# A change to a kernel

A Trainium2 kernel in Tile. Each change is traced through the code before it is run; then its result is given, and at the end why.

## The inputs

From the reference program:

~~~python
kernel_name = 'mk_adj_resnorm_d4_adj_512_239d31'
~~~

The reference program's inputs, by name, type and shape:

~~~text
x: float32 [3327, 512]
adj: int32 [3327, 3327]
L0_gnn_W: float32 [8, 512, 64]
L0_gnn_a1: float32 [8, 64]
L0_gnn_a2: float32 [8, 64]
L1_gnn_W_self: float32 [512, 512]
L1_gnn_b_self: float32 [512]
L1_gnn_W_nb: float32 [512, 512]
L1_gnn_b_nb: float32 [512]
L1_gnn_W_comb: float32 [1024, 512]
L1_gnn_b_comb: float32 [512]
L2_gnn_W_nb: float32 [512, 512]
L2_gnn_b_nb: float32 [512]
L2_gnn_W_line: float32 [512, 512]
L2_gnn_b_line: float32 [512]
L3_gnn_W: float32 [4, 128, 128]
L3_gnn_a: float32 [4, 256]
~~~

## The kernel

This version passes the check below. Parts that the changes do not touch are left out, as marked.

~~~python
from contextlib import ExitStack
import concourse.bass as bass
import concourse.tile as tile
from concourse import mybir
from concourse.masks import make_identity
from concourse._compat import with_exitstack
F32 = mybir.dt.float32
BF16 = mybir.dt.bfloat16
I32 = mybir.dt.int32
I8 = mybir.dt.int8
U16 = mybir.dt.uint16
U32 = mybir.dt.uint32
# ... lines 13 to 17 left out
DRAM = bass.MemoryType.DRAM
P = 128
# ... lines 20 to 46 left out
):
    nc = tc.nc
    N, D = x.shape
    NB = (N + P - 1) // P
    NP = NB * P
    LAST = N - (NB - 1) * P
# ... lines 53 to 55 left out
    const = ctx.enter_context(tc.tile_pool(name="const", bufs=1))
    dram = ctx.enter_context(tc.tile_pool(name="dram", bufs=1, space=DRAM))
# ... lines 58 to 71 left out
    if LAST < P:
        nc.gpsimd.affine_select(out=valid, in_=valid, compare_op=ALU.is_ge, fill=0.0,
                                base=LAST - 1, pattern=[[0, 1]], channel_multiplier=-1)
# ... lines 75 to 102 left out
    def layernorm_store(fin, y, b, dst):
        st = fin.tile([P, 6], F32, name="st")
        nc.vector.bn_stats(st, y)
        mv = fin.tile([P, 2], F32, name="mv")
        nc.vector.bn_aggr(mv, st)
        rs = fin.tile([P, 1], F32, name="rs")
# ... lines 109 to 118 left out
        for c0 in range(0, n, P):
# ... lines 120 to 125 left out
    def gat(lname, src, dst, H, OUT, load_weights, first):
        FUSED = OUT < P
        M = OUT + 1 if FUSED else OUT
        HM = H * M
        with ExitStack() as lay:
            keep = lay.enter_context(tc.tile_pool(name=lname + "keep", bufs=1))
# ... lines 132 to 142 left out
            with tc.tile_pool(name=lname + "pw", bufs=1) as wp, \
                    tc.tile_pool(name=lname + "px", bufs=3) as xp, \
                    tc.tile_pool(name=lname + "pp", bufs=2, space=PSUM) as ps:
# ... lines 146 to 152 left out
                for b in range(NB):
                    xb = xp.tile([P, D], F32, name="xb")
# ... lines 155 to 158 left out
                    xt = xp.tile([P, DC, P], F32, name="xt")
# ... lines 160 to 177 left out
            with ExitStack() as pa:
                one = pa.enter_context(tc.tile_pool(name=lname + "a1", bufs=1))
                two = pa.enter_context(tc.tile_pool(name=lname + "a2", bufs=2))
# ... lines 181 to 184 left out
                for b in range(NB):
# ... lines 186 to 188 left out
                    if first:
# ... lines 190 to 194 left out
                        near = one.tile([P, NP], BF16, name="near")
                        nc.vector.tensor_scalar(near, cum, KEEP, 2.0, ALU.is_le, ALU.add)
                        code = two.tile([P, NP], BF16, name="code")
# ... lines 198 to 215 left out
            with tc.tile_pool(name=lname + "s", bufs=2) as sp, \
                    tc.tile_pool(name=lname + "sp", bufs=2, space=PSUM) as ps:
# ... lines 218 to 231 left out
            with ExitStack() as pm:
                one = pm.enter_context(tc.tile_pool(name=lname + "m1", bufs=1))
                two = pm.enter_context(tc.tile_pool(name=lname + "m2", bufs=2))
                tp = pm.enter_context(tc.tile_pool(name=lname + "mt", bufs=4))
                fin = pm.enter_context(tc.tile_pool(name=lname + "mf", bufs=2))
# ... lines 237 to 242 left out
                with tc.tile_pool(name=lname + "cp", bufs=1, space=PSUM) as ps:
# ... lines 244 to 251 left out
                G = 512 // M
                for b0, nb in chunks(7):
                    W = nb * P
# ... lines 255 to 260 left out
                    for h in range(H):
# ... lines 262 to 265 left out
                        acc = ps.tile([P, 2, 512], F32, name="acc")
                        if not FUSED:
                            den = ps.tile([1, 2, 512], F32, name="den", bufs=1)
                        for j in range(NB):
                            t = tp.tile([P, 7 * P], F32, name="t")
                            tw = t[:, :W]
                            t3 = tw.rearrange("p (b i) -> p b i", i=P)
                            nc.scalar.activation(tw, ur[:, 1, :W], AF.Identity, bias=af2[:, h, j:j + 1])
                            nc.vector.scalar_tensor_tensor(tw, ur[:, 0, :W], f[:, H + h, j:j + 1], tw,
                                                           ALU.add, ALU.max)
                            nc.vector.scalar_tensor_tensor(t3, cc[:, :nb, j, :], BIG, t3, ALU.mult, ALU.min)
                            nc.scalar.activation(tw, tw, AF.Exp)
                            for s in range(2):
                                nc.tensor.matmul(acc[:M, s, :hw], wh[:, j, h * M:(h + 1) * M],
# ... lines 280 to 284 left out
                        for s in range(2):
                            nc.tensor.matmul(acc[:M, s, :hw], colsum[:, h * M:(h + 1) * M],
                                             empty[:, s * hw:(s + 1) * hw], start=False, stop=True)
                        ot = two.tile([P, 7 * P], F32, name="ot")
                        nc.scalar.copy(ot[:M, :W].rearrange("p (s i) -> p s i", s=2), acc[:M, :, :hw])
                        rden = two.tile([P, 7, 1], F32, name="rden")
                        if not FUSED:
# ... lines 292 to 295 left out
                            nc.scalar.copy(dr[:, :W].rearrange("p (s i) -> p s i", s=2), den[:, :, :hw])
# ... lines 297 to 299 left out
                            nc.vector.reciprocal(rden[:, :nb], pd[:, :nb])
                        for q0 in range(0, nb, G):
                            n = min(G, nb - q0)
                            pt = ps.tile([P, G, M], F32, name="pt", tag="tr")
# ... lines 304 to 306 left out
                            if FUSED:
                                nc.vector.reciprocal(rden[:, q0:q0 + n], pt[:, :n, OUT:M])
                            nc.vector.tensor_mul(hb[:, q0:q0 + n, h, :], pt[:, :n, :OUT],
                                                 rden[:, q0:q0 + n].to_broadcast([P, n, OUT]))
                    for q in range(nb):
                        xb = fin.tile([P, D], F32, name="xb")
                        load_block(xb, src, b0 + q)
                        hq = hb[:, q].rearrange("p h o -> p (h o)")
                        e = fin.tile([P, D], F32, name="e")
                        nc.vector.tensor_scalar(e, hq, 0.0, None, ALU.min)
                        nc.scalar.activation(e, e, AF.Exp)
                        nc.vector.tensor_scalar(hq, hq, 0.0, None, ALU.max)
                        nc.vector.scalar_tensor_tensor(e, e, -1.0, hq, ALU.add, ALU.add)
                        nc.vector.tensor_add(e, e, xb)
                        layernorm_store(fin, e, b0 + q, dst)
    def aggregate(lname, src, dst, edge, rrow, load_weights, dense):
        with ExitStack() as lay:
            one = lay.enter_context(tc.tile_pool(name=lname + "1", bufs=1))
            two = lay.enter_context(tc.tile_pool(name=lname + "2", bufs=2))
            three = lay.enter_context(tc.tile_pool(name=lname + "3", bufs=3))
            fin = lay.enter_context(tc.tile_pool(name=lname + "f", bufs=2))
            pa = lay.enter_context(tc.tile_pool(name=lname + "pa", bufs=1, space=PSUM))
            ps = lay.enter_context(tc.tile_pool(name=lname + "ps", bufs=2, space=PSUM))
# ... lines 330 to 333 left out
            for b0, nb in chunks(4):
                W = nb * P
# ... lines 336 to 339 left out
                acc = pa.tile([P, DC, 512], F32, name="acc")
                for j in range(NB):
# ... lines 342 to 344 left out
                    for c in range(DC):
                        nc.tensor.matmul(acc[:, c, :W], xr[:, j, c * P:(c + 1) * P], mw,
                                         start=j == 0, stop=j == NB - 1)
                at = two.tile([P, DC, 4 * P], F32, name="at")
                for c in range(DC):
                    nc.vector.tensor_mul(at[:, c, :W], acc[:, c, :W], rr[:, :W])
                xt = two.tile([P, DC, 4 * P], F32, name="xt")
                for c in range(DC):
# ... lines 353 to 355 left out
                    nc.scalar.copy(xt[:, c, :W], pt[:, :W])
                dense(one, fin, ps, weights, b0, nb, at, xt, xr, dst)
    def transposed_weight(one, two, ps, src, name):
        wt = one.tile([P, DC, D], F32, name=name)
        raw = two.tile([P, DC, D], F32, name="raw", bufs=1)
        nc.sync.dma_start(raw, src.rearrange("(c p) d -> p c d", p=P))
        for c in range(DC):
# ... lines 363 to 365 left out
            nc.scalar.copy(wt[:, c, :], pt)
        return wt
    def l0_weights(wp, xp):
        H, _, OUT = l0_w.shape
        w = wp.tile([P, DC, H, OUT], F32, name="w")
        for c in range(DC):
            nc.sync.dma_start(w[:, c], l0_w[:, c * P:(c + 1) * P, :].rearrange("h p o -> p h o"))
        a = wp.tile([P, 2, H, OUT], F32, name="a")
# ... lines 374 to 393 left out
    def l1_dense(one, fin, ps, weights, b0, nb, at, xt, xr, dst):
        ws, wn, wc, bc, bs = weights
        W = nb * P
        comb = one.tile([P, 2 * DC, 4 * P], F32, name="comb")
        for s, (w, v) in enumerate(((ws, xt), (wn, at))):
            for o in range(DC):
# ... lines 400 to 403 left out
                nc.scalar.activation(comb[:, s * DC + o, :W], pt[:, :W], AF.Identity, bias=bs[:, s, o:o + 1])
        for q in range(nb):
            po = ps.tile([P, D], F32, name="po")
            for c in range(2 * DC):
                nc.tensor.matmul(po, comb[:, c, q * P:(q + 1) * P], wc[:, c, :],
                                 start=c == 0, stop=c == 2 * DC - 1)
            y = fin.tile([P, D], F32, name="e")
            nc.vector.tensor_add(y, po, bc)
            nc.vector.scalar_tensor_tensor(y, y, 0.0, xr[:, b0 + q, :], ALU.max, ALU.add)
            layernorm_store(fin, y, b0 + q, dst)
# ... lines 414 to 416 left out
    def l2_weights(one, two, ps):
        wn = transposed_weight(one, two, ps, l2_w_nb, "wn")
        wl = transposed_weight(one, two, ps, l2_w_line, "wl")
        bn = one.tile([P, D], F32, name="bn")
        nc.sync.dma_start(bn, row(l2_b_nb, D))
        bl = one.tile([P, D], F32, name="bl")
        nc.sync.dma_start(bl, row(l2_b_line, D))
        return wn, wl, bn, bl
    def l2_dense(one, fin, ps, weights, b0, nb, at, xt, xr, dst):
        wn, wl, bn, bl = weights
        for q in range(nb):
            z = []
            for name, w, bias, v in (("xj", wn, bn, at), ("xi", wl, bl, xt)):
                po = ps.tile([P, D], F32, name="po")
                for c in range(DC):
                    nc.tensor.matmul(po, v[:, c, q * P:(q + 1) * P], w[:, c, :],
                                     start=c == 0, stop=c == DC - 1)
                zz = fin.tile([P, D], F32, name=name)
                nc.vector.tensor_add(zz, po, bias)
                nc.vector.scalar_tensor_tensor(zz, zz, SAGE_ALPHA, zz, ALU.mult, ALU.max)
                z.append(zz)
            y = fin.tile([P, D], F32, name="e")
            nc.vector.scalar_tensor_tensor(y, z[0], nonempty[:, b0 + q:b0 + q + 1], z[1], ALU.mult, ALU.add)
            nc.vector.tensor_add(y, y, xr[:, b0 + q, :])
            layernorm_store(fin, y, b0 + q, dst)
    aggregate("l2", xs_d[1], xs_d[2], l2_edge, 2, l2_weights, l2_dense)
    def l3_weights(wp, xp):
        H, K, OUT = l3_w.shape
        Q = OUT // 4
        raw = wp.tile([P, H, 4, Q], F32, name="raw")
        nc.sync.dma_start(raw.rearrange("p h s q -> p h (s q)"), l3_w.rearrange("h p o -> p h o"))
        neg = wp.tile([P, H, 4, Q], F32, name="neg")
        nc.vector.tensor_scalar(neg, raw, -1.0, None, ALU.mult)
        w = wp.tile([P, DC, H, OUT], F32, name="w")
        r, i, j, k = range(4)
        table = (((raw, r), (raw, i), (raw, j), (raw, k)),
# ... lines 453 to 455 left out
        for c in range(4):
            for s in range(4):
                part, at = table[c][s]
                nc.vector.tensor_copy(w[:, c, :, s * Q:(s + 1) * Q], part[:, :, at, :])
        a = wp.tile([P, 2, H, OUT], F32, name="a")
        for s in range(2):
            nc.sync.dma_start(a[:, s], bass.AP(tensor=l3_a.tensor, offset=l3_a.offset + s * OUT,
                                               ap=[[0, P], [2 * OUT, H], [1, OUT]]))
        return w, a
    gat("l3", xs_d[2], out, l3_w.shape[0], l3_w.shape[2], l3_weights, False)
HEAVY = ((0, 9, 14, 120, 9, 3), (9, 18, 14, 120, 9, 3), (18, 27, 14, 120, 9, 3))
CAPS = (0, 19, 15, 13, 11, 10, 10, 9, 9, 8, 8, 7, 7, 7, 7, 7, 6, 6, 6, 6, 6, 6, 6, 6, 5, 5)
SLOTS = (0, 48, 40, 40, 32, 32, 32, 32, 32) + (24,) * 17
# ... lines 469 to 480 stand in the diff
class Banks:
    def __init__(self, rest, **pools):
        self.rest, self.pools = rest, pools
    def tile(self, *args, **kw):
        return self.pools.get(kw.get("tag", kw["name"]), self.rest).tile(*args, **kw)
class Stages:
    def __init__(self):
        self.live = []
    def add(self, stages):
        self.live.append(stages)
    def step(self):
        for stages in list(self.live):
            if next(stages, self) is self:
                self.live.remove(stages)
    def drain(self, between=lambda: None):
        while self.live:
            self.step()
            between()
@with_exitstack
def sparse_path(ctx, tc, flag_i, x, adj, l0_w, l0_a1, l0_a2, l1_w_self, l1_b_self, l1_w_nb, l1_b_nb,
                l1_w_comb, l1_b_comb, l2_w_nb, l2_b_nb, l2_w_line, l2_b_line, l3_w, l3_a, out):
    nc = tc.nc
    N, D = x.shape
    NB = (N + P - 1) // P
    NP = NB * P
    LAST = N - (NB - 1) * P
# ... lines 507 to 513 stand in the diff
        return lay.enter_context(tc.tile_pool(name=name, bufs=bufs, reuse_waits="tile", **kw))
    const = pool_in(ctx, "s_const")
    dram = ctx.enter_context(tc.tile_pool(name="s_dram", bufs=1, space=DRAM))
    keep = pool_in(ctx, "s_keep")
    lists = []
    for b in range(NB):
        parts = HEAVY if b == 0 else ((0, SEGMENTS[b], CAPS[b], SLOTS[b], SEGMENTS[b], 1),)
        total = parts[-1][1]
        lists.append([])
        for q, (s0, s1, L, K, n, rounds) in enumerate(parts):
            cuts = [int(NP * ((s0 + (s1 - s0) * s / n) / total) ** 2) // 2 * 2 for s in range(n + 1)]
# ... lines 525 to 531 stand in the diff
    chunks_of = [sum(l.L for l in ls) for ls in lists]
    cnt = keep.tile([P, NL], F32, name="cnt")
    dgs = keep.tile([P, NL], F32, name="dgs")
    starts = keep.tile([P, NL], F32, name="starts")
    half = keep.tile([P, 2, NB], F32, name="half")
    deg = keep.tile([P, NB], F32, name="deg")
# ... lines 538 to 545 stand in the diff
    ident = const.tile([P, P], F32, name="s_ident")
# ... lines 547 to 555 stand in the diff
    nc.gpsimd.memset(mhalf, -0.5)
    phalf = const.tile([P, 1], F32, name="s_phalf")
    nc.gpsimd.memset(phalf, 0.5)
    before = const.tile([P, P], F32, name="before")
    nc.gpsimd.affine_select(out=before, in_=ones, compare_op=ALU.is_gt, fill=0.0,
                            base=0, pattern=[[1, P]], channel_multiplier=-1)
    middle = const.tile([P, P], F32, name="middle")
    nc.vector.scalar_tensor_tensor(middle, ident, -0.5, before, ALU.mult, ALU.subtract)
    step = const.tile([P, P], F32, name="step")
    nc.vector.tensor_copy(step, ident)
    nc.vector.tensor_sub(step[:, 1:], ident[:, 1:], ident[:, :P - 1])
    valid = const.tile([P, 1], F32, name="s_valid")
    nc.gpsimd.memset(valid, 1.0)
    nc.gpsimd.affine_select(out=valid, in_=valid, compare_op=ALU.is_ge, fill=0.0,
                            base=LAST - 1, pattern=[[0, 1]], channel_multiplier=-1)
    dls = [const.tile([P, KMAX + 3], F32, name=f"dl{k}") for k in range(2)]
    for dl in dls:
        nc.gpsimd.memset(dl[:, 0:1], 1.0)
    H0, _, OUT0 = l0_w.shape
# ... lines 575 to 584 stand in the diff
    def store(dst_d, b, t, shift=0):
        for p0, p1 in rows_of(b):
            nc.sync.dma_start(dst_d[shift + b * P + p0:shift + b * P + p1, :], t[p0:p1])
    def load(t, src_d, b):
        if b == NB - 1:
            nc.gpsimd.memset(t[96:P, :], 0.0)
        for p0, p1 in rows_of(b):
            nc.sync.dma_start(t[p0:p1], src_d[b * P + p0:b * P + p1, :])
    def transposed(pool, ps, src):
        pt = ps.tile([P, DC, P], F32, name="pt", tag="tr")
        for c in range(DC):
            nc.tensor.transpose(pt[:, c, :], src[:, c * P:(c + 1) * P], ident)
        xt = pool.tile([P, DC, P], F32, name="xt")
        nc.scalar.copy(xt, pt)
        return xt
    def times(ps, xt, w):
        po = ps.tile([P, D], F32, name="po")
        for c in range(DC):
            nc.tensor.matmul(po, xt[:, c, :], w[:, c], start=c == 0, stop=c == DC - 1)
        return po
    def moments(fin, y):
        st = fin.tile([P, 6], F32, name="st")
# ... lines 607 to 616 stand in the diff
        abs_ = [[big.tile([P, HW], I32, name=f"ab{k}{s}") for s in range(2)] for k in range(1)]
        for ab in abs_:
            nc.gpsimd.memset(ab[1][:, HW - 1:], 0)
        def fetch(b):
            ab = abs_[b % len(abs_)]
            for s in range(2):
# ... lines 623 to 628 left out
        def masks(b, ab):
            ms = []
            for s in range(2):
                m = big.tile([P, HW], BF16, name="m", bufs=2)
                nc.scalar.activation(m, ab[s], AF.Sign, accum_out=half[:, s, b:b + 1])
                ms.append(m)
# ... lines 635 to 637 left out
        for b in range(NB):
            ab = fetch(b + 1) if b + 1 < NB else None
            val = big.tile([P, NP], U16, name="val")
            for s in range(2):
                nc.vector.tensor_mul(val[:, s * HW:(s + 1) * HW], ms[s], code[:, s * HW:(s + 1) * HW])
            many = len(lists[b]) > 1
            if many:
                nc.vector.tensor_add(deg[:, b:b + 1], half[:, 0, b:b + 1], half[:, 1, b:b + 1])
                lone = mid.tile([P, 1], F32, name="lone")
                nc.vector.tensor_scalar(lone, deg[:, b:b + 1], 0.0, None, ALU.is_equal)
            seen = None
            for q, l in enumerate(lists[b]):
                L, K, cuts, rounds, a = l.L, l.K, l.cuts, l.rounds, l.at
                E = 1 if l.near is None else 2
                dg = dgs[:, a:a + 1]
                start = starts[:, a:a + 1]
                if not many:
                    nc.vector.tensor_scalar(dg, half[:, 0, b:b + 1], half[:, 1, b:b + 1], 1.0, ALU.add, ALU.max)
                n = (len(cuts) - 1) * rounds
                cand = mid.tile([P, n, 8], F32, name="cand")
                for s in range(len(cuts) - 1):
# ... lines 659 to 664 left out
                    if s == (len(cuts) - 1) // 2:
                        if q == 0 and ab is not None:
# ... lines 667 to 669 left out
                sl = mid.tile([P, K + E], F32, name="sl")
# ... lines 671 to 677 left out
                nc.vector.tensor_scalar(some, slots, 0.0, None, ALU.is_gt, ALU.add, accum_out=cnt[:, a:a + 1])
                if not many:
                    nc.vector.tensor_scalar(slots[:, 0:1], slots[:, 0:1], 1.0, None, ALU.max)
                elif q == 0:
                    nc.vector.tensor_tensor(slots[:, 0:1], slots[:, 0:1], lone, ALU.max)
                    nc.vector.tensor_tensor(dg, lone, cnt[:, a:a + 1], ALU.max)
# ... lines 684 to 688 left out
                nc.scalar.copy(start, p1[:, 0:1])
                nc.scalar.copy(sl[:, 0:1], p1[:, 0:1])
                nc.scalar.activation(l.nmid, p1[:, 1:2], AF.Identity, bias=phalf)
                nc.scalar.mul(l.reach, dg, 0.5)
                yield None
                if l.near is not None:
                    upto = mid.tile([P, 1], F32, name="upto", bufs=2)
                    if seen is None:
# ... lines 697 to 702 left out
                nc.tensor.matmul(p2[:, :K + E], step, sl, start=True, stop=True)
                dl = dls[a % 2]
                nc.scalar.copy(dl[:, 1:1 + K + E], p2[:, :K + E])
                W = K + E + 1
                G = min(SPAN, 512 // W)
                for c0 in range(0, L, G):
                    g = min(G, L - c0)
                    u = mid.tile([P, g * P], F32, name="u")
                    nc.vector.tensor_scalar(u, place[:, c0 * P:(c0 + g) * P], start, None, ALU.is_ge)
                    yield None
                    pv = ps.tile([P, 512], F32, name="pv", tag="po")
# ... lines 714 to 717 left out
                    nc.scalar.copy(vc[:, :g * W], pv[:, :g * W])
# ... lines 719 to 721 left out
                    nc.vector.tensor_sub(off[:, :, 0], pos[:, c0:c0 + g], v[:, :, 1])
# ... lines 723 to 726 left out
                    with nc.allow_low_precision(reason="whole numbers below 4096"):
                        nc.vector.tensor_reduce(l.idx[:, c0:c0 + g], eq, AX.X, ALU.add)
                    nc.vector.scalar_tensor_tensor(l.dst[:, c0:c0 + g], l.idx[:, c0:c0 + g], 0.0, v[:, :, 0],
                                                   ALU.is_gt, ALU.mult)
                    if l.near is not None:
                        nc.vector.tensor_sub(off[:, :, 0], pos[:, c0:c0 + g], v[:, :, 2])
                        nc.vector.scalar_tensor_tensor(l.near[:, c0:c0 + g], off[:, :, 0], -KEEP,
                                                       l.dst[:, c0:c0 + g], ALU.is_ge, ALU.mult)
            yield b
    def groups():
        for b in range(NB):
            at = 0
            for l in lists[b]:
                n = -(-l.L // GROUP)
                c0 = 0
                for k in range(n):
                    g = l.L // n + (k < l.L % n)
# ... lines 744 to 758 stand in the diff
    class Gat:
        def __init__(self, name, table, H, OUT, w, wa, k):
# ... lines 761 to 766 stand in the diff
            for c in range(DC):
                nc.tensor.matmul(pf, xt[:, c, :], self.wa[:, c, :], start=c == 0, stop=c == DC - 1)
            return pw, pf
        def write(self, b, pool, pw, pf, pmean):
            H, OUT = self.H, self.OUT
            tb = pool.tile([P, H, self.M], F32, name="tg")
            nc.scalar.copy(tb[:, :, :OUT], pw.rearrange("p (h o) -> p h o", h=H))
            nc.vector.tensor_copy(self.fall[:, :2 * H, b], pf)
            nc.vector.tensor_copy(tb[:, :, OUT], pf[:, H:])
            nc.vector.tensor_scalar(tb[:, :, OUT + 1], pf[:, H:], GAT_ALPHA, None, ALU.mult)
            nc.vector.tensor_scalar(self.fall[:, 2 * H:, b], pf[:, H:], -1.0, None, ALU.mult)
            store(self.table, b, tb.rearrange("p h m -> p (h m)"), 2)
            nc.tensor.matmul(pmean, valid if b == NB - 1 else ones[:, 0:1], tb[:, :, :OUT],
                             start=b == 0, stop=b == NB - 1)
        def finish(self, pool, ps, pmean):
            H, OUT = self.H, self.OUT
# ... lines 783 to 785 left out
            nc.vector.tensor_reduce(mx, self.fall[:, H:, :], AX.X, ALU.max)
# ... lines 787 to 791 left out
            nc.vector.tensor_scalar(dg, ident[:2 * H, :2 * H], mc, None, ALU.mult)
# ... lines 793 to 797 left out
            nc.vector.tensor_scalar(mean[:, :, OUT + 1], bc[0:1, :H], GAT_ALPHA, None, ALU.mult)
            for r in range(2):
                nc.sync.dma_start(self.table[r:r + 1, :], mean.rearrange("p h m -> p (h m)"))
            f1 = self.fall[:, :H, :]
            sh = pool.tile([P, H, NB], F32, name="sh")
            nc.vector.tensor_tensor(sh, f1, bc[:, :H, None].to_broadcast([P, H, NB]), ALU.add)
            nc.vector.scalar_tensor_tensor(sh, sh, GAT_ALPHA, sh, ALU.mult, ALU.max)
            u = self.fall[:, H:2 * H, :]
# ... lines 806 to 811 stand in the diff
            nc.vector.tensor_reduce(mxs, sp, AX.X, ALU.max)
            nc.vector.tensor_scalar(spread[:, self.k:self.k + 1], mxs, RANGE, None, ALU.is_gt)
        def group(self, item, pools, accs, done):
            b, l, c0, g, at = item
            gp, sp, pacc, pone = pools
# ... lines 817 to 830 stand in the diff
            nc.vector.tensor_tensor(sc[:, :g], pe[:, :g], Gh[:, :, :, OUT:].rearrange("p c h s -> p c s h"), ALU.add)
            nc.vector.tensor_tensor(sc[:, :g, 0], sc[:, :g, 0], sc[:, :g, 1], ALU.max)
            w = pone.tile([P, GROUP, H], F32, name="w")
            nc.scalar.activation(w[:, :g], sc[:, :g, 0], AF.Exp)
            nc.scalar.activation(Gh[:, :, :, OUT], sc[:, :g, 0], AF.Exp)
            yield
            Gc = G[:, :g, :].rearrange("p c (h m) -> p (c h) m", m=M)
            nc.vector.tensor_mul(Gc[:, :, :OUT], Gc[:, :, :OUT],
                                 w[:, :g].rearrange("p c (h o) -> p (c h) o", o=1).to_broadcast([P, g * H, OUT]))
            if at == 0:
                accs[b] = [pacc.tile([P, hh, M], F32, name="acc") for s in range(2)]
            for c in range(g):
                for s in range(2):
                    nc.tensor.matmul(accs[b][s], S[:, c, :], G[:, c, s * hh * M:(s + 1) * hh * M],
                                     start=at + c == 0, stop=at + c == chunks_of[b] - 1)
            if at + g == chunks_of[b]:
                done(b, accs.pop(b))
        def summed(self, fin, acc, xb):
            H, OUT = self.H, self.OUT
            hh = H // 2
            rden = fin.tile([P, 2, hh, 1], F32, name="rden")
# ... lines 852 to 867 stand in the diff
        for c in range(DC):
            for s in range(2):
                pr = tmp.tile([P, H, OUT], F32, name="pr")
                nc.vector.tensor_mul(pr, w[:, c], a[:, s])
                nc.vector.tensor_reduce(wa[:, c, s * H:(s + 1) * H], pr, AX.X, ALU.add)
    wpool = pool_in(ctx, "s_w")
    w3 = wpool.tile([P, DC, H3, OUT3], F32, name="w3")
    wa3 = wpool.tile([P, DC, 2 * H3], F32, name="wa3")
    lay = ExitStack()
    wlay = pool_in(lay, "l1w")
    wx = wlay.tile([P, DC, D], F32, name="wx")
# ... lines 879 to 884 stand in the diff
        wp = pool_in(pro, "l0pw")
        xp = pool_in(pro, "l0px", 2)
        ps2 = pool_in(pro, "l0pp2", 2, space=PSUM)
        ps1 = pool_in(pro, "l0pp1", 1, space=PSUM)
        ps = Banks(ps1, po=ps2)
        banks = Banks(ps1, po=ps2)
        made = structure(big, mid, banks)
        w0 = wp.tile([P, DC, H0, OUT0], F32, name="w0")
        for c in range(DC):
            nc.sync.dma_start(w0[:, c], l0_w[:, c * P:(c + 1) * P, :].rearrange("h p o -> p h o"))
        a0 = wp.tile([P, 2, H0, OUT0], F32, name="a0")
        for s, src in enumerate((l0_a1, l0_a2)):
            nc.sync.dma_start(a0[:, s].rearrange("p h o -> p (h o)"), row(src, H0 * OUT0))
        wa0 = wp.tile([P, DC, 2 * H0], F32, name="wa0")
# ... lines 899 to 901 left out
        score_weights(wa0, xp, w0, a0, H0, OUT0)
        def projection(b):
            xb = xp.tile([P, D], F32, name="xb", bufs=3)
            load(xb, x, b)
            yield
            xt = transposed(xp, ps, xb)
            yield
            pw, pf = g0.products(ps, xt)
            yield
            g0.write(b, xp, pw, pf, pmean)
        def fused_weights():
            wc = wp.tile([P, 2 * DC, D], F32, name="wc")
            nc.sync.dma_start(wc, l1_w_comb.rearrange("(c p) o -> p c o", p=P))
            bc = wp.tile([P, D], F32, name="bcomb")
            nc.sync.dma_start(bc, row(l1_b_comb, D))
            bs = wp.tile([P, 2 * DC, 1], F32, name="bs")
# ... lines 918 to 920 left out
            for s, (src, o) in enumerate(((l1_w_self, wx), (l1_w_nb, wn))):
                for i in range(DC):
                    raw = xp.tile([P, D], F32, name="xb", bufs=3)
                    nc.sync.dma_start(raw, src[i * P:(i + 1) * P, :])
                    yield
                    rt = transposed(xp, ps, raw)
                    yield
                    po = times(ps, rt, wc[:, s * DC:(s + 1) * DC, :])
                    nc.scalar.copy(o[:, i, :], po)
            pb = ps.tile([P, D], F32, name="po")
            for k in range(2 * DC):
                bb = wp.tile([P, P], F32, name="bb", bufs=2)
# ... lines 933 to 940 stand in the diff
            for k in range(n):
                b = next(made, None)
                whole = b is not None or ready == NB - 1
                ready = ready if b is None else b
        fused = Stages()
        for t in range(NB):
            work.add(projection(t))
            work.step()
            more(2)
            if t == 4:
                fused.add(fused_weights())
            fused.step()
        work.drain(more)
        fused.drain(more)
        g0.finish(xp, ps, pmean)
        while not whole:
            more()
    pools = (pool_in(lay, "l0g", 5), pool_in(lay, "l0s", 2),
             pool_in(lay, "l0pa", 4, space=PSUM), pool_in(lay, "l0p1", 1, space=PSUM))
    fin = pool_in(lay, "l0f")
    ps = pools[3]
    banks.rest, banks.pools = ps, {}
    accs, xin = {}, {}
    def layer0(b, acc):
        work.add(layer0_end(b, acc))
    def layer0_end(b, acc):
        yield
        e, mv, rs = yield from g0.summed(fin, acc, xin.pop(b))
        x1 = fin.tile([P, D], F32, name="x1", bufs=2)
        scaled(x1, e, mv, rs)
        store(x1_d, b, x1)
        xt = transposed(fin, ps, x1)
# ... lines 973 to 979 stand in the diff
        store(z1_d, b, zb)
    for item in groups():
        b, at = item[0], item[4]
        while ready < b:
            more()
        if at == 0:
            xin[b] = fin.tile([P, D], F32, name="xb", bufs=3)
            load(xin[b], x, b)
        work.add(g0.group(item, pools, accs, layer0))
        more()
        work.step()
        more()
# ... lines 992 to 997 stand in the diff
    nc.vector.tensor_scalar(rdeg, deg, 1.0, None, ALU.max)
    nc.vector.tensor_scalar(rnear, rdeg[:, 0:1], KEEP, None, ALU.min)
    nc.vector.reciprocal(rdeg, rdeg)
# ... lines 1001 to 1014 stand in the diff
        wp = pool_in(lay, "l2w")
        wn2 = wp.tile([P, DC, D], F32, name="wn2")
        wl2 = wp.tile([P, DC, D], F32, name="wl2")
        bn = wp.tile([P, D], F32, name="bn")
# ... lines 1019 to 1031 stand in the diff
                    raw = fin.tile([P, D], F32, name="raw")
                    nc.sync.dma_start(raw, src[k * P:(k + 1) * P, :])
                    yield
                    pt = ps.tile([P, DC, P], F32, name="pt", tag="tr")
                    for c in range(DC):
                        nc.tensor.transpose(pt[:, c, :], raw[:, c * P:(c + 1) * P], ident)
                    nc.scalar.copy(o[:, :, k * P:(k + 1) * P], pt)
        def score_parts():
            Q = OUT3 // 4
            raw3 = wp.tile([P, H3, 4, Q], F32, name="raw3")
            nc.sync.dma_start(raw3.rearrange("p h s q -> p h (s q)"), l3_w.rearrange("h p o -> p h o"))
            a3 = wp.tile([P, 2, H3, OUT3], F32, name="a3")
# ... lines 1044 to 1047 left out
            neg3 = wp.tile([P, H3, 4, Q], F32, name="neg3")
            nc.vector.tensor_scalar(neg3, raw3, -1.0, None, ALU.mult)
# ... lines 1050 to 1054 left out
            for c in range(4):
                yield
                for s in range(4):
                    part, at = signs[c][s]
                    nc.vector.tensor_copy(w3[:, c, :, s * Q:(s + 1) * Q], part[:, :, at, :])
            yield
            score_weights(wa3, wp, w3, a3, H3, OUT3)
        def layer1(b, acc):
# ... lines 1063 to 1086 stand in the diff
        work.add(score_parts())
# ... lines 1088 to 1098 stand in the diff
        fin = pool_in(lay, "l2f", 2)
        pacc, ps2 = pool_in(lay, "l2pa", 2, space=PSUM), pool_in(lay, "l2p2", 2, space=PSUM)
        ps1 = pool_in(lay, "l2p1", 1, space=PSUM)
        ps = Banks(ps1, po=ps2)
        g3 = Gat("g3", t3_d, H3, OUT3, w3, wa3, 1)
        pmean = ps.tile([1, D], F32, name="pmean")
        def layer2(b, acc):
            work.add(layer2_end(b, acc))
        def layer2_end(b, acc):
# ... lines 1108 to 1118 stand in the diff
            yield
            g3.write(b, fin, pw, pf, pmean)
        for item in groups():
            work.add(mean_group(item, t2_d, True, gp, sp, pacc, accs, layer2))
            work.step()
        work.drain()
        g3.finish(fin, ps, pmean)
    with ExitStack() as lay:
        pools = (pool_in(lay, "l3g", 6), pool_in(lay, "l3s", 3),
                 pool_in(lay, "l3pa", 4, space=PSUM), pool_in(lay, "l3p1", 2, space=PSUM))
        fin = pool_in(lay, "l3f", 2)
        def layer3(b, acc):
            work.add(layer3_end(b, acc))
        def layer3_end(b, acc):
# ... lines 1133 to 1139 stand in the diff
            bad = fin.tile([P, 2, NL], F32, name="bad")
            nc.vector.memset(bad, 0.0)
            n0 = len(HEAVY)
            found = fin.tile([P, NB], F32, name="found")
            nc.vector.tensor_copy(found[:, 1:], cnt[:, n0:])
            nc.vector.tensor_reduce(found[:, 0:1], cnt[:, :n0], AX.X, ALU.add)
# ... lines 1146 to 1148 left out
            for ls in lists:
                for l in ls:
                    nc.gpsimd.memset(room[:, l.at:l.at + 1], float(l.L * P))
# ... lines 1152 to 1154 left out
            nc.vector.tensor_reduce(tot[:, 0:1], bad, AX.XY, ALU.add)
            nc.vector.tensor_reduce(tot[:, 1:2], spread, AX.X, ALU.add)
            nc.vector.tensor_add(tot[:, 0:1], tot[:, 0:1], tot[:, 1:2])
            yield
            pt = pools[3].tile([P, GROUP, 2, H3], F32, name="pe")
            nc.tensor.matmul(pt[0:1, 0, 0, 0:1], tot[:, 0:1], ones[:, 0:1], start=True, stop=True)
            nc.vector.tensor_copy(flag_i, pt[0:1, 0, 0, 0:1])
        work.add(verdict())
        for item in groups():
            work.add(g3.group(item, pools, accs, layer3))
            work.step()
        work.drain()
@with_exitstack
def kernel_body(ctx: ExitStack, tc: tile.TileContext, *args):
    nc = tc.nc
    pool = ctx.enter_context(tc.tile_pool(name="flagp", bufs=1))
# ... lines 1171 to 1179 left out
def kernel(**inputs):
# ... lines 1181 to 1183 left out
    from concourse import mybir as _mybir
    from concourse.bass_utils import run_bass_kernel_spmd as _run
    nc = _bacc.Bacc("TRN2", target_bir_lowering=False, num_devices=1)
    arrays, args = {}, []
    for name in _INS:
        a = _np.ascontiguousarray(inputs[name])
        arrays[f"in_{name}_dram"] = a
        args.append(nc.dram_tensor(f"in_{name}_dram", a.shape, _mybir.dt.from_np(a.dtype), kind="ExternalInput").ap())
    for i, (shape, dtype) in enumerate(_OUTS):
        dt = _mybir.dt.from_np(_np.dtype(dtype))
        args.append(nc.dram_tensor(f"out_{i}_dram", shape, dt, kind="ExternalOutput").ap())
# ... lines 1195 to 1199 left out
~~~

## The check

Each version is built for the chip and then run in the instruction-level simulator with its race detector on. The run must end, and the outputs must be finite and agree with the reference within bounds. A version can fail by a data race, a semaphore race, a deadlock, NaN or inf, wrong values, a read of memory that it has not written, or a refusal by the build. The simulator fills memory that was never written with NaN and refuses most reads of bytes that still belong to an earlier tile. Tile gives a tile its slot at its first write; tiles of one tag take their slots in the order in which the code first writes them, while other ready work may be reordered; a deadlock over slots is found when the kernel is built.

## Change 1, to the kernel above

~~~diff
--- before.py
+++ after.py
@@ -469,12 +469,13 @@
 SEGMENTS = (0, 16, 12, 10, 9, 8, 8, 8, 7, 7, 7, 7, 7, 6, 6, 6, 6, 6, 6, 6, 6, 6, 6, 6, 6, 6)
 GROUP = 4
 SPAN = 10
+LATE = 4
 RANGE = 60.0
 class EdgeList:
     def __init__(self, pool, name, cuts, L, K, rounds, at):
         self.cuts, self.L, self.K, self.rounds, self.at = cuts, L, K, rounds, at
         self.idx = pool.tile([P, L], U32, name=f"idx{name}")
-        self.dst = pool.tile([P, L], F32, name=f"dst{name}")
+        self.dst = pool.tile([P, L], BF16, name=f"dst{name}")
         self.near = None
         self.nmid = pool.tile([P, 1], F32, name=f"nmid{name}")
         self.reach = pool.tile([P, 1], F32, name=f"reach{name}")
@@ -507,7 +508,6 @@
     DC = D // P
     HW = NP // 2
     assert LAST == P - 1 and NB % 2 == 0
-    ctx.enter_context(tc.manual_schedule())
     def row(src, n, rows=P):
         return bass.AP(tensor=src.tensor, offset=src.offset, ap=[[0, rows], [1, n]])
     def pool_in(lay, name, bufs=1, **kw):
@@ -525,7 +525,7 @@
             cuts = [c for i, c in enumerate(cuts) if i in (0, n) or c >= 8 * rounds]
             lists[b].append(EdgeList(keep, f"{b}_{q}", cuts, L, K, rounds, sum(map(len, lists)) - 0))
     for l in lists[0]:
-        l.near = keep.tile([P, l.L], F32, name="near" + l.idx.name)
+        l.near = keep.tile([P, l.L], BF16, name="near" + l.idx.name)
     NL = sum(map(len, lists))
     LMAX = max(l.L for ls in lists for l in ls)
     KMAX = max(l.K for ls in lists for l in ls)
@@ -538,8 +538,8 @@
     rdeg = keep.tile([P, NB], F32, name="rdeg")
     rnear = keep.tile([P, 1], F32, name="rnear")
     spread = keep.tile([P, 2], F32, name="spread")
-    def iota(name, n, dtype, step, base, mult):
-        t = const.tile([P, n], dtype, name=name)
+    def iota(name, n, dtype, step, base, mult, pool=const):
+        t = pool.tile([P, n], dtype, name=name)
         nc.gpsimd.iota(t, pattern=[[step, n]], base=base, channel_multiplier=mult,
                        allow_small_or_imprecise_dtypes=True)
         return t
@@ -547,9 +547,8 @@
     make_identity(nc, ident)
     ones = const.tile([P, P], F32, name="s_ones")
     nc.gpsimd.memset(ones, 1.0)
-    code = iota("code", NP, U16, 1, 2, 0)
     place = iota("place", LMAX * P, I16, 1, 0, 0)
-    lane1 = iota("lane1", P, F32, 1, 1, 0)
+    lane1 = iota("lane1", P, BF16, 1, 1, 0)
     slot = iota("slot", KMAX, F32, 1, 0, 0)
     pos = iota("pos", LMAX, F32, P, 0, 1)
     mhalf = const.tile([P, 1], F32, name="s_mhalf")
@@ -575,10 +574,10 @@
     H3, _, OUT3 = l3_w.shape
     ROWS = N + 2
     t0_d = dram.tile([ROWS, H0 * (OUT0 + 2)], F32, name="t0_d")
-    t1_d = dram.tile([ROWS, D], F32, name="t1_d")
+    t1_d = dram.tile([ROWS, 3 * D], BF16, name="t1_d")
     x1_d = dram.tile([NP, D], F32, name="x1_d")
     z1_d = dram.tile([NP, D], F32, name="z1_d")
-    t2_d = dram.tile([ROWS, D], F32, name="t2_d")
+    t2_d = dram.tile([ROWS, 3 * D], BF16, name="t2_d")
     t3_d = dram.tile([ROWS, H3 * (OUT3 + 2)], F32, name="t3_d")
     def rows_of(b):
         return [(0, P)] if b < NB - 1 else [(0, 112), (112, LAST)]
@@ -607,10 +606,20 @@
         nc.vector.bn_stats(st, y)
         mv = fin.tile([P, 2], F32, name="mv")
         nc.vector.bn_aggr(mv, st)
+        return mv
+    def rstd(fin, mv):
         rs = fin.tile([P, 1], F32, name="rs")
         nc.gpsimd.tensor_scalar(rs, mv[:, 1:2], EPS, 1.0, ALU.add, ALU.mult)
         nc.gpsimd.tensor_tensor(rs, rs, mhalf, ALU.pow)
-        return mv, rs
+        return rs
+    def pieces(t3, t):
+        nc.scalar.copy(t3[:, 0], t)
+        yield
+        nc.vector.tensor_sub(t, t, t3[:, 0])
+        yield
+        nc.scalar.copy(t3[:, 1], t)
+        yield
+        nc.vector.tensor_sub(t3[:, 2], t, t3[:, 1])
     def scaled(o, y, mv, rs):
         nc.vector.tensor_scalar(o, y, mv[:, 0:1], rs, ALU.subtract, ALU.mult)
     def structure(big, mid, ps):
@@ -744,15 +753,15 @@
                     yield b, l, c0, g, at
                     c0 += g
                     at += g
-    def gather(pool, table, l, c0, g, width):
-        t = pool.tile([P, GROUP, width], F32, name="gt")
+    def gather(pool, table, l, c0, g, width, dtype=F32):
+        t = pool.tile([P, GROUP, width], dtype, name="gt")
         for c in range(g):
             nc.gpsimd.indirect_dma_start(
                 out=t[:, c, :], out_offset=None, in_=table[:, :],
                 in_offset=bass.IndirectOffsetOnAxis(ap=l.idx[:, c0 + c:c0 + c + 1], axis=0))
         return t
-    def select(pool, which, c0, g):
-        s = pool.tile([P, GROUP, P], F32, name="sel")
+    def select(pool, which, c0, g, dtype=F32):
+        s = pool.tile([P, GROUP, P], dtype, name="sel")
         nc.vector.tensor_tensor(s[:, :g, :], lane1[:, None, :].to_broadcast([P, g, P]),
                                 which[:, c0:c0 + g, None].to_broadcast([P, g, P]), ALU.is_equal)
         return s
@@ -761,6 +770,7 @@
             self.table, self.H, self.OUT, self.w, self.wa, self.k = table, H, OUT, w, wa, k
             self.M = OUT + 2
             self.fall = keep.tile([P, 3 * H, NB], F32, name=name + "fall")
+            self.own = keep.tile([P, 3, 2 * H, NB], BF16, name=name + "own")
         def products(self, ps, xt):
             pw = times(ps, xt, self.w)
             pf = ps.tile([P, 2 * self.H], F32, name="pf")
@@ -806,6 +816,8 @@
             v = self.fall[:, 2 * H:, :]
             nc.vector.tensor_sub(u, f1, sh)
             nc.vector.scalar_tensor_tensor(v, f1, GAT_ALPHA, sh, ALU.mult, ALU.subtract)
+            for _ in pieces(self.own, self.fall[:, H:, :]):
+                pass
             sp = pool.tile([P, H], F32, name="sp")
             nc.vector.tensor_add(sp, bc[:, :H], bc[:, H:])
             mxs = pool.tile([P, 1], F32, name="mxs")
@@ -817,14 +829,17 @@
             H, OUT, M = self.H, self.OUT, self.M
             hh = H // 2
             G = gather(gp, self.table, l, c0, g, H * M)
-            ds = sp.tile([P, GROUP * P], F32, name="ds")
-            nc.scalar.activation(ds[:, :g * P], place[:, c0 * P:(c0 + g) * P], AF.Abs, bias=l.nmid)
+            far = sp.tile([P, GROUP * P], F32, name="far")
+            nc.scalar.activation(far[:, :g * P], place[:, c0 * P:(c0 + g) * P], AF.Abs, bias=l.nmid)
             yield
             S = select(sp, l.dst, c0, g)
-            nc.vector.tensor_scalar(ds[:, :g * P], ds[:, :g * P], l.reach, None, ALU.is_lt)
+            ds = sp.tile([P, GROUP * P], BF16, name="ds")
+            nc.vector.tensor_scalar(ds[:, :g * P], far[:, :g * P], l.reach, None, ALU.is_lt)
             pe = pone.tile([P, GROUP, 2, H], F32, name="pe")
             for c in range(g):
-                nc.tensor.matmul(pe[:, c], ds[:, c * P:(c + 1) * P], self.fall[:, H:, b], start=True, stop=True)
+                for k in range(3):
+                    nc.tensor.matmul(pe[:, c], ds[:, c * P:(c + 1) * P], self.own[:, k, :, b],
+                                     start=k == 0, stop=k == 2)
             yield
             sc = sp.tile([P, GROUP, 2, H], F32, name="sc")
             Gh = G[:, :g, :].rearrange("p c (h m) -> p c h m", m=M)
@@ -852,16 +867,18 @@
             h = fin.tile([P, 2, hh, OUT], F32, name="h")
             for s in range(2):
                 nc.vector.tensor_scalar(rden[:, s], acc[s][:, :, OUT:OUT + 1], 1e-30, None, ALU.max)
-                nc.vector.reciprocal(rden[:, s], rden[:, s])
+            nc.vector.reciprocal(rden, rden)
+            for s in range(2):
                 nc.vector.tensor_mul(h[:, s], acc[s][:, :, :OUT], rden[:, s].to_broadcast([P, hh, OUT]))
             hq = h.rearrange("p s h o -> p (s h o)")
             e = fin.tile([P, D], F32, name="e")
-            nc.vector.tensor_scalar(e, hq, 0.0, None, ALU.min)
-            nc.scalar.activation(e, e, AF.Exp)
+            nc.scalar.activation(e, hq, AF.Exp)
+            yield
             nc.vector.scalar_tensor_tensor(hq, hq, 0.0, xb, ALU.max, ALU.add)
-            yield
-            nc.vector.tensor_add(e, e, hq)
-            mv, rs = moments(fin, e)
+            nc.vector.scalar_tensor_tensor(e, e, 1.0, hq, ALU.min, ALU.add)
+            mv = moments(fin, e)
+            yield
+            rs = rstd(fin, mv)
             yield
             return e, mv, rs
     def score_weights(wa, tmp, w, a, H, OUT):
@@ -879,6 +896,7 @@
     wn = wlay.tile([P, DC, D], F32, name="wn1")
     bias1 = wlay.tile([P, D], F32, name="bias1")
     big = pool_in(lay, "l0big")
+    code = iota("code", NP, U16, 1, 2, 0, big)
     mid = pool_in(lay, "l0mid")
     work = Stages()
     with ExitStack() as pro:
@@ -933,8 +951,12 @@
                 nc.vector.tensor_copy(bb, bs[:, k].to_broadcast([P, P]))
                 nc.tensor.matmul(pb, bb, wc[:, k, :], start=k == 0, stop=k == 2 * DC - 1)
             nc.vector.tensor_add(bias1, pb, bc)
+            lone = xp.tile([1, D], F32, name="lone")
+            lone3 = xp.tile([1, 3, D], BF16, name="lone3")
+            nc.vector.tensor_copy(lone, bias1[0:1, :])
+            yield from pieces(lone3, lone)
             for r in range(2):
-                nc.sync.dma_start(t1_d[r:r + 1, :], bias1[0:1, :])
+                nc.sync.dma_start(t1_d[r:r + 1, :], lone3.rearrange("p s d -> p (s d)"))
         ready, whole = -1, True
         def more(n=1):
             nonlocal ready, whole
@@ -973,7 +995,10 @@
         yield
         tb = fin.tile([P, D], F32, name="tb", bufs=2)
         nc.vector.tensor_add(tb, times(ps, xt, wn), bias1)
-        store(t1_d, b, tb, 2)
+        t3 = fin.tile([P, 3, D], BF16, name="t3", bufs=2)
+        for _ in pieces(t3, tb):
+            pass
+        store(t1_d, b, t3.rearrange("p s d -> p (s d)"), 2)
         yield
         zb = fin.tile([P, D], F32, name="tb", bufs=2)
         nc.scalar.copy(zb, times(ps, xt, wx))
@@ -992,6 +1017,7 @@
     assert ready == NB - 1
     work.drain()
     lay.close()
+    ctx.enter_context(tc.manual_schedule())
     xpool = pool_in(ctx, "s_x")
     xres = [xpool.tile([P, D], F32, name=f"xres{b}") for b in range(NB)]
     nc.vector.tensor_add(deg, half[:, 0, :], half[:, 1, :])
@@ -1001,14 +1027,16 @@
     nc.vector.reciprocal(rnear, rnear)
     def mean_group(item, table, near, gp, sp, pacc, accs, done):
         b, l, c0, g, at = item
-        G = gather(gp, table, l, c0, g, D)
+        G = gather(gp, table, l, c0, g, 3 * D, BF16)
         yield
-        S = select(sp, l.near if near and l.near is not None else l.dst, c0, g)
+        S = select(sp, l.near if near and l.near is not None else l.dst, c0, g, BF16)
         yield
         if at == 0:
             accs[b] = pacc.tile([P, D], F32, name="acc")
         for c in range(g):
-            nc.tensor.matmul(accs[b], S[:, c, :], G[:, c, :], start=at + c == 0, stop=at + c == chunks_of[b] - 1)
+            for k in range(3):
+                nc.tensor.matmul(accs[b], S[:, c, :], G[:, c, k * D:(k + 1) * D],
+                                 start=at + c + k == 0, stop=k == 2 and at + c == chunks_of[b] - 1)
         if at + g == chunks_of[b]:
             done(b, accs.pop(b))
     with ExitStack() as lay:
@@ -1019,13 +1047,15 @@
         nc.sync.dma_start(bn, row(l2_b_nb, D))
         bl = wp.tile([P, D], F32, name="bl")
         nc.sync.dma_start(bl, row(l2_b_line, D))
-        zero = wp.tile([1, D], F32, name="zero")
+        zero = wp.tile([1, 3 * D], BF16, name="zero")
         nc.gpsimd.memset(zero, 0.0)
         for r in range(2):
             nc.sync.dma_start(t2_d[r:r + 1, :], zero)
-        gp, sp = pool_in(lay, "l1g", 5), pool_in(lay, "l1s", 3)
+        gp, sp = pool_in(lay, "l1g", 4), pool_in(lay, "l1s", 3)
         fin = pool_in(lay, "l1f", 2)
         pacc, ps = pool_in(lay, "l1pa", 2, space=PSUM), pool_in(lay, "l1ps", 2, space=PSUM)
+        xts = pool_in(lay, "l1xt", LATE + 2)
+        late = []
         def transposed_weights():
             for src, o in ((l2_w_nb, wn2), (l2_w_line, wl2)):
                 for k in range(DC):
@@ -1063,24 +1093,39 @@
             work.add(layer1_end(b, acc))
         def layer1_end(b, acc):
             yield
-            xb, zb = xin.pop(b)
+            zb = xin.pop(b)
             y = fin.tile([P, D], F32, name="e")
             nc.vector.scalar_tensor_tensor(y, acc, rdeg[:, b:b + 1], zb, ALU.mult, ALU.add)
-            nc.vector.scalar_tensor_tensor(y, y, 0.0, xb, ALU.max, ALU.add)
-            mv, rs = moments(fin, y)
-            yield
-            x2 = fin.tile([P, D], F32, name="x2")
+            nc.vector.scalar_tensor_tensor(y, y, 0.0, xres[b], ALU.max, ALU.add)
+            mv = moments(fin, y)
+            yield
+            rs = rstd(fin, mv)
+            yield
+            x2 = xres[b]
             scaled(x2, y, mv, rs)
-            xt = transposed(fin, ps, x2)
+            yield
+            xt = transposed(xts, ps, x2)
+            yield
+            po = times(ps, xt, wn2)
             yield
             tb = fin.tile([P, D], F32, name="tb")
-            nc.vector.tensor_add(tb, times(ps, xt, wn2), bn)
-            store(t2_d, b, tb, 2)
+            nc.vector.tensor_add(tb, po, bn)
+            t3 = fin.tile([P, 3, D], BF16, name="t3")
+            own = own_part(b, xt)
+            if b < NB - LATE:
+                work.add(own)
+            else:
+                late.append(own)
+            yield from pieces(t3, tb)
+            store(t2_d, b, t3.rearrange("p s d -> p (s d)"), 2)
+        def own_part(b, xt):
+            yield
+            po = times(ps, xt, wl2)
             yield
             xi = fin.tile([P, D], F32, name="xi")
-            nc.vector.tensor_add(xi, times(ps, xt, wl2), bl)
+            nc.vector.tensor_add(xi, po, bl)
             nc.vector.scalar_tensor_tensor(xi, xi, SAGE_ALPHA, xi, ALU.mult, ALU.max)
-            nc.vector.tensor_add(xres[b], xi, x2)
+            nc.vector.tensor_add(xres[b], xi, xres[b])
         prep = transposed_weights()
         for k in range(2 * DC + 1):
             next(prep, None)
@@ -1088,11 +1133,17 @@
         for item in groups():
             b, at = item[0], item[4]
             if at == 0:
-                xin[b] = [fin.tile([P, D], F32, name=n, bufs=3) for n in ("xb", "zb")]
-                load(xin[b][0], x1_d, b)
-                load(xin[b][1], z1_d, b)
+                load(xres[b], x1_d, b)
+                xin[b] = fin.tile([P, D], F32, name="zb", bufs=3)
+                load(xin[b], z1_d, b)
             work.add(mean_group(item, t1_d, False, gp, sp, pacc, accs, layer1))
             work.step()
+        while work.live:
+            work.step()
+            if late and len(late) + len(work.live) < LATE + 2:
+                work.add(late.pop(0))
+        for own in late:
+            work.add(own)
         work.drain()
     with ExitStack() as lay:
         gp, sp = pool_in(lay, "l2g", 5), pool_in(lay, "l2s", 3)
@@ -1108,11 +1159,15 @@
             yield
             y = fin.tile([P, D], F32, name="e")
             nc.scalar.mul(y, acc, rnear if b == 0 else rdeg[:, b:b + 1])
+            yield
             nc.vector.scalar_tensor_tensor(y, y, SAGE_ALPHA, y, ALU.mult, ALU.max)
             nc.vector.tensor_add(y, y, xres[b])
-            mv, rs = moments(fin, y)
+            mv = moments(fin, y)
+            yield
+            rs = rstd(fin, mv)
             yield
             scaled(xres[b], y, mv, rs)
+            yield
             xt = transposed(fin, ps, xres[b])
             yield
             pw, pf = g3.products(ps, xt)
@@ -1133,7 +1188,9 @@
             yield
             e, mv, rs = yield from g3.summed(fin, acc, xres[b])
             o = fin.tile([P, D], F32, name="o")
-            scaled(o, e, mv, rs)
+            nm = fin.tile([P, 1], F32, name="nm")
+            nc.vector.scalar_tensor_tensor(nm, mv[:, 0:1], -1.0, rs, ALU.mult, ALU.mult)
+            nc.scalar.activation(o, e, AF.Identity, bias=nm, scale=rs)
             store(out, b, o)
         def verdict():
             yield
~~~

### Trace

1. Hunks, in order.
- LATE=4; `dst`, `near`, `lane1` become BF16.
- `manual_schedule` moves from the start of `sparse_path` to after `lay.close()`, so layer 0 is scheduled by Tile.
- `code` moves from `const` to `big`.
- `t1_d`, `t2_d` become [ROWS, 3*D] BF16.
- `moments` is split into `moments` and `rstd`; `pieces` is new.
- `gather`, `select` take a dtype.
- `Gat.own` [P,3,2H,NB] BF16 is new; `far` F32 and `ds` BF16 replace `ds`; `pe` takes three matmuls per chunk.
- `summed` has a new ELU form and one more stage.
- `lone`, `lone3`, `t3`, `zero` carry the three pieces.
- Layer 1: `gp` 5 to 4, pool `l1xt` of 6, `xres` loaded in place of `xb`, `own_part`, `late`.
- Layers 2 and 3: extra yields; `nm` and an ACT affine.

2. BF16 indices. `lane1` holds 1..128 and bf16 is exact to 256. `l.dst` is `(idx > 0) * v[:, :, 0]`, which is matched against `lane1`, so useful values are at most 128. `near` multiplies a 0/1 by `l.dst`. Each matmul has matching operands: `S` and `G` F32 in `Gat.group`, BF16 in `mean_group`; `ds` and `own` BF16. Whether left-out lines use `lane1` is not visible.

3. `pieces`. `t3[:,0]` = bf16(t); `t -= t3[:,0]`; `t3[:,1]` = bf16(t); `t3[:,2] = t - t3[:,1]`. Three 8-bit pieces cover an F32 mantissa. It destroys `t`: does anyone read `self.fall[:, H:]` later? `mx`, `sh`, `u`, `v` come before it, `sp` reads `bc`, and the group now reads `self.own[:, k, :, b]`. `tb` is not read after its pieces, and `lone` is a copy of `bias1`. No reader is hurt.

4. PSUM flags. `pe[:, c]` runs k=0 start, k=1, k=2 stop, then the next c. The Trainium skill's PSUM page says the first matmul clears bits, not data, over the bank; the group of c is complete by then, so nothing is lost. `mean_group` starts only at `at + c + k == 0` and stops at k=2 of the last chunk: a single group for each `acc`.

5. ELU. Was exp(min(h,0)) + max(h,0) + xb; now min(exp(h),1) + max(h,0) + xb, the same value. Could exp overflow? h is a weighted mean of projected features. Inf would need h above 88. `hq` is overwritten by VectorE after ACT read it, which is an ordinary tracked WAR.

6. Layer 0 slots. `fin = pool_in(lay, "l0f")` has one buffer. Later blocks have 2 groups (L of 5 to 8), so ends start 2 steps apart. Stages of an end: n1 writes `e`, n2 `mv`, n3 `rs`, n4 `scaled(x1, e, mv, rs)`. Block b+1 reaches its n1 at b's n3, so `e(b+1)` is written in the code before `e(b)` is last read. In strict program order this could be a cycle: one slot, the writer ahead of the reader, if the reader's engine in turn waits for work behind the writer. Here the moved `manual_schedule` matters: layer 0 is traced before it. The exp of b+1 waits, while `scaled` of b needs only `rs(b)`, `mv(b)` and an `x1` slot (bufs=2, whose earlier holder is b-2). None of these depends on `e(b+1)`, so other ready work may go ahead. `mv(b+1)` comes at b's n4, after b's reads; `h` and `rden` of b end at n2. The remaining tags keep reads before the write that reuses them, so dependencies stay acyclic. The cycle does not form.

7. Layer 0 with reordering: are data orders still kept? DRAM tables are `dram` tiles, and SBUF/PSUM accesses are tracked tile by tile, so semaphores come from Tile. `code` is bound before the generator `made` first runs.

8. Layer 1 in manual order. End stages: n1 `e`, n2 `rs`, n3 `x2`, n4 `xt`, n5 `po`, n6 `tb`/`t3`, n9 store. Own part: added at n6, idles at n7, `po` at n8, `xi` at n9. With period 2, `e` (n1 to n3), `tb` and `t3` (n6 to n9) hold two at most: block b+2 writes `t3` at b's n10. `zb` bufs=3: block at t frees at t+5, the fourth is taken at t+6. `gt` bufs=4: written at τ, read at τ+2, so 3 live.
`po` bufs=2: at b's n9 end b+2 takes one while own(b) still holds one; end b+1's was read at n8. Two live, which fits. Period 3 puts an end and an own in the same step, both read in the next.

9. The tail. Let T be the step of the last group. End 25 starts at T+3, 24 at T+1, 23 at T-1, 22 at T-3. own(21) takes `po` at T+3 and reads it at T+4. At T+4 live is 4 and late 1, so own(22) is added; own(23) after T+6; own(24) after T+7. At T+6 end 24 and own(22) hold `po`; at T+8 end 25 and own(23); at T+9 both are read before own(24) allocates. Two suffice. `late` empties inside the `while`, so the final `for own in late` adds nothing. `xt(25)` at T+7 needs `xt(19)`, long free: 6 slots hold.

10. `xres`. Loaded when `at == 0`, read at n1, overwritten at n3, transposed at n4, summed in place by own. The last block gets `memset(t[96:P])` and then its 127 rows. Every byte is written before it is read; layer 2 begins after `work.drain()`.

11. Layer 2: `e` n1 to n4, two buffers, period 2; `pw`/`pf` taken at n6, read at n7. Layer 3: `e` n1 to n4 in two buffers. `nm` = -mean*rs with a [P,1] scale and bias is legal on ACT.

12. SBUF in layer 1, bytes per partition, D=512, NB=26. The printed input shapes give a head count of 8 in layer 0 and 4 in layer 3. `const` 9376 (KMAX 120). `keep`: 4096 lists + 928 + 7488 fall and own = 12512. `s_x` 53248. `s_w` 8320. `l2w`: 8192*2 + 2048*2 + 3072 + 2048 + 4096 + 2048 + 2048 = 33792. `gp` 4*12288 = 49152. `sp` 3072. `fin`: e, tb, xi, raw 16384, t3 6144, zb 6144, small 192 = 28864. `xts` 12288. Sum 210624, flag 32. The SBUF page gives about 208 KiB = 212992: some 2.3 KB free. With 8 heads in layer 3 it would miss by a few hundred bytes, so this is the tightest place, but the printed shapes favour a fit. Layer 2 drops `l2w` and `xts` for 12288 more in `gp` and fits. Layer 0 cannot be totalled.

13. Weighing: no certain fault is found. The riskiest access is the early write of `e(b+1)` in the one-buffer `l0f`, closed by `ctx.enter_context(tc.manual_schedule())` standing after layer 0; next is the layer 1 space. The forecast is that the version passes, with a build refusal or a slot deadlock as the main alternatives.

Verdict before the run: it passes the check (chance of passing: 73 in 100).

### Result

The version passed the check. It also gave the right result on a Trainium2 chip.

## Why change 1 passed

A near version deadlocked:

~~~text
DeadlockException: Deadlock detected!
Tile xt_4020 (needed by I-4021, InstTensorCopy from kernel.py::597) is waiting for a slot of tag 'xt' (without tag= or offset=, a tile's tag is its name) of pool 'l0f' (bufs=1); all of that tag's slots are held by xt_3709.
Tile p2_4068 (needed by I-4069, InstMatmult from kernel.py::712) is waiting for a slot of tag 'tr' of pool 'l0p1' (bufs=1); all of that tag's slots are held by pt_4015.
Tile sl_4221 (needed by I-4222, InstMax from kernel.py::683) is waiting for a slot of tag 'sl' (without tag= or offset=, a tile's tag is its name) of pool 'l0mid' (bufs=1); all of that tag's slots are held by sl_3994.
[cut]
~~~

From that version to this one:

~~~diff
--- before.py
+++ after.py
@@ -867,5 +867,7 @@
             h = fin.tile([P, 2, hh, OUT], F32, name="h")
             for s in range(2):
-                nc.vector.reciprocal(rden[:, s], acc[s][:, :, OUT:OUT + 1])
+                nc.vector.tensor_scalar(rden[:, s], acc[s][:, :, OUT:OUT + 1], 1e-30, None, ALU.max)
+            nc.vector.reciprocal(rden, rden)
+            for s in range(2):
                 nc.vector.tensor_mul(h[:, s], acc[s][:, :, :OUT], rden[:, s].to_broadcast([P, hh, OUT]))
             hq = h.rearrange("p s h o -> p (s h o)")
@@ -994,6 +996,7 @@
         tb = fin.tile([P, D], F32, name="tb", bufs=2)
         nc.vector.tensor_add(tb, times(ps, xt, wn), bias1)
-        t3 = fin.tile([P, 3, D], BF16, name="t3")
-        yield from pieces(t3, tb)
+        t3 = fin.tile([P, 3, D], BF16, name="t3", bufs=2)
+        for _ in pieces(t3, tb):
+            pass
         store(t1_d, b, t3.rearrange("p s d -> p (s d)"), 2)
         yield
~~~

The weak place is the single `xt` slot of layer 0's pool, `fin = pool_in(lay, "l0f")`. `layer0_end` writes `xt` at stage n4 and reads it last in `times(ps, xt, wx)`. In this version `for _ in pieces(t3, tb): pass` runs all pieces inside n5, so that read falls in n6. Later blocks have two groups, so block b+1 writes its `xt` at b's n6. `Stages.step` visits b first, so b's read is traced before the next write.

The near version had `yield from pieces(t3, tb)`. Its three yields move the `wx` read to n9, after block b+1's `xt` in code order. The message fits: `xt_4020` waits for `xt_3709`. `pt_4015` is likely the tile copied into `xt_4020`, and holds the only `tr` slot that `p2_4068` needs. The rest of the message is cut, but for two-group blocks the printed code closes the cycle: b's `wx` product at n9 takes its `po` slot, in the one-buffer pool, after block b+1's `wn` product at b's n7, and that product reads the `xt` that is still waiting. The `pv` tiles, which use `tag="po"` and follow `p2`, likely add a second path through `p2_4068`.

The rule comes from the check's terms: tiles of one tag take slots in code order, so reordering cannot break a cycle running through several tags. The pass shows the build and simulator accept this version; the chip run was right too. The repair also gives `t3`, whose order the yields inverted in the same way, a second buffer, and it clamps `rden`; the printed part of the message names neither.

The trace in hindsight. The forecast was right. Step 6 decided it, with the right pool, the two-step spacing and the stage numbers, but it worked out `e` and covered `xt` with "The remaining tags keep reads before the write that reuses them". That holds for `xt`: last `xt` read at b's n6, next write later in the same step. It is false for `xb` (bufs=3): with two-group blocks, block b+3's `load(xin[b], x, b)` is traced one step before b's n2 reads `xb`. The pass shows that this inversion, like that of `e`, does no harm. Step 13 credits the moved `manual_schedule` line; the printed difference leaves that line alone, so the near version deadlocked with it in place, and it is not enough by itself. The pass settles the inverted `e` order, the fit of layer 1 in SBUF (not the total of 210624 bytes) and the two-slot `po` tail. Step 2 left unseen uses of `lane1` open.

To carry over. When yields are added inside a staged generator, recount for every single-buffer tag it still holds whether the last read stays ahead of the next block's first write in code order. Where it does not, follow the waits through the shared PSUM tags before trusting the scheduler to reorder.
